# Transformer layer with feed-forward, relative-position attention, and second feed-forward

A Trainium2 kernel in raw Bass for eight cores, and a series of changes to it. Each change is traced through the code, then its result is given.

Python code appends instructions and waits to five queues, one per engine; each compute engine counts completions on its own semaphore (`pe`, `ac`, `ve`, `gm`), and DMAs raise named semaphores by 16. `emit_attn` walks 8 head pairs times 16 query tiles, 128 trips in all. Trip `n` adds content scores to position scores for tile `n`, prepares position scores for tile `n + 2`, and runs transposes and PV matmuls for tile `n - 1`, with the last PV step of tile `n - 2` at `c == 0`. PSUM is cut into fixed banks: `BK_T` takes banks 4 and 5, and `BK_PV` in bank 6 holds both the PV sums and the transposed reciprocals that a scalar copy moves to `RZ`. Tokens such as `rz_tok`, `pv_free`, `t_free` and `pt_free` carry the counts that order each reuse of a buffer.

## The inputs

The reference program's inputs, by name, type and shape, before any split over the cores:

~~~text
L0_attn_x: float32 [8, 2048, 1024]
L0_attn_Wq: float32 [1024, 1024]
L0_attn_bq: float32 [1024]
L0_attn_Wk: float32 [1024, 1024]
L0_attn_bk: float32 [1024]
L0_attn_Wv: float32 [1024, 1024]
L0_attn_bv: float32 [1024]
L0_attn_Wo: float32 [1024, 1024]
L0_attn_bo: float32 [1024]
L0_attn_rel_table: float32 [2047, 64]
L0_ffn_controller: float32 [1024, 32, 4]
L0_ffn_f1: float32 [1024, 32, 4, 32]
L0_ffn_bias: float32 [32, 4, 32]
L0_ffn_f2: float32 [32, 4, 32, 1024]
~~~

## The kernel

This version passes the check below. Parts that the changes do not touch are left out, as marked.

~~~python
import numpy as np
from contextlib import ExitStack
import concourse.bass as bass
import concourse.mybir as mybir
from concourse.bass_utils import run_bass_kernel_spmd
from concourse.ap import AP
F32 = mybir.dt.float32
AF = mybir.ActivationFunctionType
ALU = mybir.AluOpType
AX = mybir.AxisListType
S = 2048
DM = 1024
NPAIR = 8
NT = 16
NES = 128
TG = 32
FF = 32
NG = 64
QW = 2175
SCRW = 52736
DO_FFN1 = True
DO_ATTN = True
DO_FFN2 = True
DBG = ""
class Bld:
    ENGS = ("sync", "gpsimd", "tensor", "vector", "scalar")
    def __init__(self, nc, stack):
        self.nc = nc
        self.stack = stack
        self.th = {e: [] for e in self.ENGS}
        self.sems = {}
        self.cnt = {}
    def sem(self, name):
        self.sems[name] = self.stack.enter_context(self.nc.semaphore(name))
        self.cnt[name] = 0
    def wait(self, eng, semname, val):
        if val is None or val <= 0:
            return
        s = self.sems[semname]
        self.th[eng].append(lambda e, s=s, v=val: e.wait_ge(s, v))
    def op(self, eng, fn, inc=None, n=1):
        if inc is None:
            self.th[eng].append(fn)
            return None
        self.cnt[inc] += n
        s = self.sems[inc]
        self.th[eng].append(lambda e, fn=fn, s=s, n=n: fn(e).then_inc(s, n))
        return self.cnt[inc]
    def dma(self, eng, out, in_, inc):
        return self.op(eng, lambda e, o=out, i=in_: e.dma_start(out=o, in_=i),
                       inc=inc, n=16)
def build_nc():
    nc = bass.Bass("TRN2", target_bir_lowering=False)
    x = nc.dram_tensor("x", [S, DM], F32, kind="ExternalInput").ap()
    wqt = nc.dram_tensor("wqt", [DM, DM], F32, kind="ExternalInput").ap()
    wkt = nc.dram_tensor("wkt", [DM, DM], F32, kind="ExternalInput").ap()
    wvt = nc.dram_tensor("wvt", [DM, DM], F32, kind="ExternalInput").ap()
    wot = nc.dram_tensor("wot", [DM, DM], F32, kind="ExternalInput").ap()
    bqs = nc.dram_tensor("bqs", [128, 8], F32, kind="ExternalInput").ap()
    bks = nc.dram_tensor("bks", [128, 8], F32, kind="ExternalInput").ap()
    bvrep = nc.dram_tensor("bvrep", [128, DM], F32, kind="ExternalInput").ap()
    borep = nc.dram_tensor("borep", [128, DM], F32, kind="ExternalInput").ap()
    gttd = nc.dram_tensor("gttd", [128, 2047], F32, kind="ExternalInput").ap()
    ctrlc = nc.dram_tensor("ctrlc", [128, 1024], F32, kind="ExternalInput").ap()
    f1r = nc.dram_tensor("f1r", [DM, NES * FF], F32, kind="ExternalInput").ap()
    f1b = nc.dram_tensor("f1b", [1, NES * FF], F32, kind="ExternalInput").ap()
    f1brep = nc.dram_tensor("f1brep", [32, NES * FF], F32, kind="ExternalInput").ap()
    f2r = nc.dram_tensor("f2r", [NES * FF, DM], F32, kind="ExternalInput").ap()
    identh = nc.dram_tensor("identh", [128, 128], F32, kind="ExternalInput").ap()
    tie4h = nc.dram_tensor("tie4h", [128, 128], F32, kind="ExternalInput").ap()
    out = nc.dram_tensor("out", [S, DM], F32, kind="ExternalOutput").ap()
    xs1 = nc.dram_tensor("xs1", [S, DM], F32).ap()
    xs2 = nc.dram_tensor("xs2", [S, DM], F32).ap()
    aofm = nc.dram_tensor("aofm", [DM, S], F32).ap()
    qsl = nc.dram_tensor("qsl", [3 * 256, QW], F32).ap()
    itb = nc.dram_tensor("itb", [NES * NG, DM], F32).ap()
    hsc = nc.dram_tensor("hsc", [S, DM], F32).ap()
    with ExitStack() as stack:
        SCR = stack.enter_context(nc.sbuf_tensor("SCR", [128, SCRW], F32))
        IDENT = stack.enter_context(nc.sbuf_tensor("IDENT", [128, 128], F32))
        TIE4 = stack.enter_context(nc.sbuf_tensor("TIE4", [128, 128], F32))
        EPS = stack.enter_context(nc.sbuf_tensor("EPS", [128, 1], F32))
        PS = stack.enter_context(nc.psum_tensor("PS", [128, 4096], F32))
        P0 = PS[:, 0:2560]
        P1 = PS[:, 2560:3584]
        P2 = PS[:, 3584:4096]
        b = Bld(nc, stack)
        for s_ in ("ld", "sx", "so", "fla", "flb", "fba", "fbb", "fbc", "fbd",
                   "gm", "qwa", "qwb", "qwc", "gra", "grb", "grc",
                   "iwa", "iwb", "rha", "rhb", "xta", "xtb", "aow",
                   "hw", "hr", "lxa", "lxb", "lxc", "lxd",
                   "rga", "rgb", "rgc", "rgd", "rhc", "rhd",
                   "xsa", "xsb", "wka", "wva", "wqa", "aox", "sp",
                   "pe", "ac", "ve"):
            b.sem(s_)
        DMA_SEMS = ("ld", "sx", "so", "fla", "flb", "fba", "fbb", "fbc", "fbd",
                    "qwa", "qwb", "qwc",
                    "gra", "grb", "grc", "iwa", "iwb", "rha", "rhb",
                    "xta", "xtb", "aow", "hw", "hr", "lxa", "lxb", "lxc", "lxd",
                    "rga", "rgb", "rgc", "rgd", "rhc", "rhd",
                    "xsa", "xsb", "wka", "wva", "wqa", "aox", "sp")
        def barrier(eng):
            for s_ in DMA_SEMS + ("gm", "pe", "ac", "ve"):
                b.wait(eng, s_, b.cnt[s_])
        def scr(lo, hi, p0=0, p1=128):
            return SCR[p0:p1, lo:hi]
        GTT = 0
        CT = 4096
        BVR = 5120
        BOR = 6144
        BQ = 7168
        BK = 7176
        STT = 7184
        ONES = 7264
        SMALL = 7280
        XA = 7296
        HBASE = XA + 16384
        TAIL = HBASE + 16384
        assert TAIL + 8448 <= SCRW
        b.dma("sync", SCR[:, CT:CT + 1024], ctrlc[:, :], "ld")
        b.dma("sync", SCR[:, BVR:BVR + 1024], bvrep[:, :], "ld")
        b.dma("sync", SCR[:, BOR:BOR + 1024], borep[:, :], "ld")
        b.dma("sync", SCR[:, BQ:BQ + 8], bqs[:, :], "ld")
        b.dma("sync", SCR[:, BK:BK + 8], bks[:, :], "ld")
        b.dma("sync", IDENT[:, :], identh[:, :], "ld")
        b.dma("sync", TIE4[:, :], tie4h[:, :], "ld")
        consts_ld = b.cnt["ld"]
        b.op("gpsimd", lambda e: e.memset(EPS[:, :], 1e-5), inc="gm", n=1)
        b.op("gpsimd", lambda e: e.memset(scr(ONES, ONES + 64, 0, 1), 1.0),
             inc="gm", n=1)
        consts_gp = b.cnt["gm"]
        def emit_ln(src_hbm, mode):
            barrier("sync")
            LXS = ("lxa", "lxb", "lxc", "lxd")
            lx_ld = []
            for ch in range(4):
                src_ap = AP(src_hbm.tensor, src_hbm.offset + 512 * DM * ch,
                            [[DM, 128], [128 * DM, 4], [1, DM]])
                lx_ld.append(b.dma("sync",
                                   AP(SCR[:, :].tensor, XA + 4096 * ch,
                                      [[SCRW, 128], [DM, 4], [1, DM]]),
                                   src_ap, LXS[ch]))
            vsum = 0
            for ch in range(4):
                b.wait("vector", LXS[ch], lx_ld[ch])
                vsum = b.op("vector",
                            lambda e, ch=ch: e.reduce_sum(
                                scr(STT + 4 * ch, STT + 4 * ch + 4),
                                AP(SCR[:, :].tensor, XA + 4096 * ch,
                                   [[SCRW, 128], [DM, 4], [1, DM]]),
                                axis=AX.X),
# ... lines 152 to 162 left out
            vmean = b.op("vector",
                         lambda e: e.tensor_scalar(
                             scr(STT + 32, STT + 48), scr(STT, STT + 16),
                             1.0 / DM, None, ALU.mult),
                         inc="ve")
            b.wait("vector", "ve", vmean)
            vmsq = b.op("vector",
                        lambda e: e.tensor_tensor(
                            scr(SMALL, SMALL + 16), scr(STT + 32, STT + 48),
                            scr(STT + 32, STT + 48), ALU.mult),
                        inc="ve")
            b.wait("vector", "ac", acs)
# ... lines 175 to 241 left out
        def emit_ffn(src_hbm, dst_hbm, h_ve):
            PRMP = XA + 0
            HFM = XA + 8192
            STG = XA + 8192
            INT = XA + 9216
            ITS = XA + 9728
# ... lines 248 to 252 left out
            XT = XA + 10240
            DS = HBASE + 8192
# ... lines 255 to 363 left out
            def load_f2(j):
                if j >= len(es_seq):
                    return
                slot = j % 4
                b.wait("sync", "pe", f2_rd[slot])
                f2_ld[slot] = b.dma(
                    "sync", scr(F2S[slot], F2S[slot] + 1024, 0, 32),
                    f2r[32 * es_seq[j]:32 * es_seq[j] + 32, :], F2SEM[slot])
# ... lines 372 to 377 left out
            NPK = len(es0_seq)
# ... lines 379 to 408 left out
            for gh in range(2):
                for grp in range(2):
# ... lines 411 to 534 left out
                    def emit_tail(st):
# ... lines 536 to 557 left out
                        for e4 in range(4):
# ... lines 559 to 593 left out
                            ac_hist[f2_idx] = acv
                            b.wait("gpsimd", "ac", acv)
                            gp_prev_it[its2] = b.dma(
                                "gpsimd",
# ... lines 598 to 617 left out
            b.wait("sync", "ve", b.cnt["ve"])
            b.wait("gpsimd", "pe", b.cnt["pe"])
            b.wait("gpsimd", "ve", b.cnt["ve"])
            b.wait("scalar", "pe", b.cnt["pe"])
            b.wait("scalar", "ve", b.cnt["ve"])
            b.wait("tensor", "ve", b.cnt["ve"])
            RHSS = (RHS2, RHS2 + 4096, DS, DS + 4096)
            RSEM_S = ("rha", "rhb", "rhc", "rhd")
            RSEM_G = ("rga", "rgb", "rgc", "rgd")
            def load_rhs(t):
                slot = t % 4
                lasts = [0, 0]
                for a in range(4):
                    g = 4 * t + a
                    src = AP(itb.tensor, g * DM, [[NG * DM, 128], [1, DM]])
                    eng = "sync" if a % 2 == 0 else "gpsimd"
                    sem = RSEM_S[slot] if a % 2 == 0 else RSEM_G[slot]
                    lasts[a % 2] = b.dma(eng,
                                         SCR[:, RHSS[slot] + 1024 * a:
                                             RHSS[slot] + 1024 * (a + 1)],
                                         src, sem)
                return lasts
            def load_xt(t, slot):
                return b.dma("scalar",
                             SCR[:, XT + 1024 * slot:XT + 1024 * (slot + 1)],
                             src_hbm[128 * t:128 * (t + 1), :],
                             "xsa" if slot == 0 else "xsb")
            pre_rhs = [load_rhs(0), load_rhs(1), load_rhs(2)]
            pre_xt = [load_xt(0, 0)]
# ... lines 647 to 650 left out
            for t in range(NT):
                if t + 3 < NT:
                    if t >= 1:
                        b.wait("sync", "pe", pesc_hist[t - 1])
                        b.wait("gpsimd", "pe", pesc_hist[t - 1])
                    pre_rhs.append(load_rhs(t + 3))
                if t + 1 < NT:
# ... lines 658 to 677 left out
                b.wait("vector", "pe", pesc_hist[t])
                b.wait("vector", "xsa" if t % 2 == 0 else "xsb", pre_xt[t])
                vres_hist[t] = b.op("vector",
                                    lambda e, t=t: e.scalar_tensor_tensor(
# ... lines 682 to 684 left out
                                        SCR[:, XT + 1024 * (t % 2):
                                            XT + 1024 * (t % 2) + 1024],
                                        ALU.mult, ALU.add),
                                    inc="ve")
                b.wait("sync", "ve", vres_hist[t])
                if t >= 1:
                    b.wait("sync", "so", st_hist[t - 1])
                st_last = b.dma("sync", dst_hbm[128 * t:128 * (t + 1), :],
                                SCR[:, XT + 1024 * (t % 2):
                                    XT + 1024 * (t % 2) + 1024], "so")
                st_hist[t] = st_last
            return st_last
        def emit_attn(src_hbm, dst_hbm, hfm_ve):
            NEG = -3.0e38
            GT, AOT, BO2 = 0, 2048, 0
            PT = (3072, 4096)
            WQ, WK, WV = 6144, 46208, 47232
            SR = (XA, XA + 4096, XA + 8192)
            QT = XA + 12288
            KT = (TAIL + 2048, XA + 14336)
            VT = (TAIL + 4096, TAIL)
            QS = (TAIL + 8192, TAIL + 9472, TAIL + 10752)
            WO = TAIL + 2048
            AOF = HBASE
            XT = SR[2]
            MX, NM, ZZ, BQS = STT, STT + 16, STT + 32, STT + 48
            RZ, RB = TAIL + 12032, TAIL + 12160
            NIT = 16 * NPAIR
            BK_Q, BK_C, BK_T, BK_PV, BK_PJ = 0, 1024, 2048, 3072, 3584
            def ap(off, dims, p0=0, np_=128):
                return AP(SCR[:, :].tensor, p0 * SCRW + off, [[SCRW, np_]] + dims)
            def pap(off, dims, p0=0, np_=128):
                return AP(PS[:, :].tensor, PS[:, :].offset + p0 * 4096 + off,
                          [[4096, np_]] + dims)
            def wt(eng, *toks):
                for t in toks:
                    if t is not None:
                        b.wait(eng, t[0], t[1])
            SEM = {"tensor": "pe", "scalar": "ac", "vector": "ve", "gpsimd": "gm"}
            def do(eng, fn, sig=True):
                if not sig:
                    b.op(eng, fn)
                    return None
                return (SEM[eng], b.op(eng, fn, inc=SEM[eng]))
            def dma(eng, out, in_, sem):
                return (sem, b.dma(eng, out, in_, sem))
            def mm(out, lhsT, rhs, start, stop, sig=False, tr=False):
                if tr:
                    return do("tensor", lambda e: e.matmul(
                        out, lhsT, rhs, start=start, stop=stop,
                        is_transpose=True), sig)
                return do("tensor", lambda e: e.matmul(
                    out, lhsT, rhs, start=start, stop=stop), sig)
            before = [(s_, b.cnt[s_]) for s_ in ("pe", "ac", "ve", "gm")]
            wt("tensor", ("ve", hfm_ve))
            wt("scalar", ("ve", hfm_ve), ("pe", b.cnt["pe"]))
            wt("vector", ("pe", b.cnt["pe"]))
            wt("gpsimd", *before)
            wt("sync", *before)
            def load_w(src, off, p, sem):
                return dma("sync", ap(off, [[128, 8], [1, 128]]),
                           AP(src.tensor, 128 * p,
                              [[DM, 128], [128 * DM, 8], [1, 128]]), sem)
            w_k = load_w(wkt, WK, 0, "wka")
            w_v = load_w(wvt, WV, 0, "wva")
            w_q = load_w(wqt, WQ, 0, "wqa")
            gt_ld = dma("sync", ap(GT, [[1, 2047]]), gttd[:, :], "ld")
            wt("vector", ("ld", b.cnt["ld"]))
            bq_tok = do("vector", lambda e: e.tensor_scalar(
                scr(BQS, BQS + 8), scr(BQ, BQ + 8), 0.125, None, ALU.mult))
            wt("scalar", bq_tok)
            state = {"pj": None, "q": [None] * 4, "k": [None, None],
                     "v": [None, None], "wk": w_k, "wv": w_v, "wq": w_q}
            def proj_qk_piece(p, dst, woff, bof, scale, wtok, nb, part):
                if part == 0:
                    wt("tensor", wtok, state["pj"])
                tok = None
                for m in (2 * part, 2 * part + 1):
                    tok = mm(PS[:, BK_PJ:BK_PJ + 512],
                             ap(woff + 128 * m, [[1, 128]]),
                             ap(HBASE + 2048 * m + 512 * nb, [[1, 512]]),
                             m == 0, m == 7, sig=(m == 7))
                if part < 3:
                    return None
                wt("scalar", tok)
                state["pj"] = do("scalar", lambda e: e.activation(
                    ap(dst + 512 * nb, [[1, 512]]), PS[:, BK_PJ:BK_PJ + 512],
                    AF.Identity, bias=scr(bof + p, bof + p + 1), scale=scale))
                return tok
            def proj_v_piece(p, c):
                wt("tensor", state["wv"] if c == 0 else None, state["pj"])
                tok = None
                for m in range(8):
                    tok = mm(PS[:, BK_PJ:BK_PJ + 128],
                             ap(HBASE + 2048 * m + 128 * c, [[1, 128]]),
                             ap(WV + 128 * m, [[1, 128]]),
                             m == 0, m == 7, sig=(m == 7))
                wt("vector", tok)
                state["pj"] = do("vector", lambda e: e.tensor_tensor(
                    ap(VT[p % 2] + 128 * c, [[1, 128]]),
                    PS[:, BK_PJ:BK_PJ + 128],
                    ap(BVR + 128 * p, [[1, 128]]), ALU.add))
                return tok
            def pieces_k(p):
                for nb in range(4):
                    for part in range(4):
                        def piece(nb=nb, part=part):
                            tok = proj_qk_piece(p, KT[p % 2], WK, BK, 1.0,
                                                state["wk"], nb, part)
                            if tok:
                                state["k"][p % 2] = state["pj"]
                            if tok and nb == 3 and p + 1 < NPAIR:
                                wt("sync", tok)
                                state["wk"] = load_w(wkt, WK, p + 1, "wka")
                        yield piece
            def pieces_v(p):
                for c in range(NT):
                    def piece(c=c):
                        tok = proj_v_piece(p, c)
                        state["v"][p % 2] = state["pj"]
                        if c == NT - 1 and p + 1 < NPAIR:
                            wt("sync", tok)
                            state["wv"] = load_w(wvt, WV, p + 1, "wva")
                    yield piece
            def pieces_q(p, nbs):
                for nb in nbs:
                    for part in range(4):
                        def piece(nb=nb, part=part):
                            tok = proj_qk_piece(p, QT, WQ, BQS, 0.125, state["wq"],
                                                nb, part)
                            if tok:
                                state["q"][nb] = state["pj"]
                            if tok and nb == 3 and p + 1 < NPAIR:
                                wt("sync", tok)
                                state["wq"] = load_w(wqt, WQ, p + 1, "wqa")
                        yield piece
            def window(q):
                if q <= 7:
                    return 0, 1151 + 128 * q, 896 - 128 * q
                return 128 * q - 896, 3071 - 128 * q, 0
# ... lines 825 to 845 left out
            QSSEM = ("qwa", "qwb", "qwc")
            def emit_qr(n, ci):
                p, q = n // 16, n % 16
                ch = qr_chunks(q)
                if ci >= len(ch):
                    return
                o, wd, g, special = ch[ci]
                wt("tensor", state["q"][q // 4], qr_free[0], gt_ld)
                tok = None
                for h in range(2):
                    tok = mm(pap(BK_Q + 512 * h, [[1, wd]]),
                             ap(QT + 128 * q, [[1, 128]], 64 * h, 64),
                             ap(GT + g, [[1, wd]], 64 * h, 64),
                             True, True, sig=(h == 1))
                slot = nqs[0] % 3
                nqs[0] += 1
                fill_first = special and q >= 8
                base = QS[slot] + (128 if fill_first else 0)
                wt("scalar", tok, qs_free[slot])
                ev = do("scalar", lambda e: e.activation(
                    ap(base, [[640, 2], [1, wd]]),
                    pap(BK_Q, [[512, 2], [1, wd]]), AF.Copy, scale=1.0))
                if special:
                    col = 0 if fill_first else wd - 1
                    fo = QS[slot] if fill_first else QS[slot] + wd
                    ev = do("scalar", lambda e: e.activation(
                        ap(fo, [[640, 2], [1, 128]]),
                        pap(BK_Q + col, [[512, 2], [0, 128]]),
                        AF.Copy, scale=1.0))
                qr_free[0] = ev
                od, wdd = o, wd
                if special:
                    wdd = wd + 128
                    od = o - 128 if fill_first else o
                wt("sync", ev)
                if n >= 3 and ci == 0:
                    wt("sync", rd_tok[n - 3])
                qs_free[slot] = dma(
                    "sync",
                    AP(qsl.tensor, (n % 3) * 256 * QW + od,
                       [[QW, 128], [128 * QW, 2], [1, wdd]]),
                    ap(QS[slot], [[640, 2], [1, wdd]]), QSSEM[slot])
                wr_tok.setdefault(n, []).append(qs_free[slot])
            def band(q):
                lo = max(0, 128 * (q - 8))
                hi = min(S, 128 * (q + 9))
                return lo, hi
            RDSEM = ("gra", "grb", "grc")
            def emit_rd(n):
                q = n % 16
                lo, hi = band(q)
                wt("gpsimd", *wr_tok[n])
                if n >= 3:
                    wt("gpsimd", t_done[n - 3])
                rd_tok[n] = dma(
                    "gpsimd",
                    ap(SR[n % 3] + lo, [[2048, 2], [1, hi - lo]]),
                    AP(qsl.tensor, (n % 3) * 256 * QW + 127 + lo,
                       [[QW - 1, 128], [128 * QW, 2], [1, hi - lo]]),
                    RDSEM[n % 3])
            c_free = [None, None]
            sc_tok = {}
            def sr(n, off, dims, h=None):
                if h is None:
                    return ap(SR[n % 3] + off, [[2048, 2]] + dims)
                return ap(SR[n % 3] + 2048 * h + off, dims)
            def emit_content(n, step):
                p, q = n // 16, n % 16
                c = 3 - step if q <= 7 else step
                wt("tensor", state["q"][q // 4], state["k"][p % 2], c_free[0])
                for h in range(2):
                    tok = mm(PS[:, BK_C + 512 * h:BK_C + 512 * (h + 1)],
                             ap(QT + 128 * q, [[1, 128]], 64 * h, 64),
                             ap(KT[p % 2] + 512 * c, [[1, 512]], 64 * h, 64),
                             True, True, sig=(h == 1))
                lo, hi = band(q)
                j0, j1 = 512 * c, 512 * (c + 1)
# ... lines 923 to 930 left out
                add = None
                for (a0, a1, cc) in parts:
                    far = sc_tok.get(n)
                    if cc is None and far is not None and a0 <= far[0] < a1:
                        wt("vector", far[1])
                    w = a1 - a0
                    in1 = (sr(n, a0, [[1, w]]) if cc is None
                           else sr(n, cc, [[0, w]]))
                    add = do("vector", lambda e, a0=a0, w=w, in1=in1:
                             e.tensor_tensor(
                                 sr(n, a0, [[1, w]]),
                                 pap(BK_C + a0 - j0, [[512, 2], [1, w]]),
                                 in1, ALU.add))
                    if cc is not None:
                        sc_tok[n] = (cc, add)
                c_free[0] = add
                wt("vector", add)
                return do("vector", lambda e: e.reduce_max(
                    ap(MX + 8 * (n % 2) + step, [[4, 2]]),
                    sr(n, j0, [[1, 512]]), axis=AX.X))
            p_tok = {}
            z_tok = {}
            rz_tok = [None]
            pv_free = [None]
            def emit_softmax(n, red):
                wt("vector", red)
                nm = NM + 2 * (n % 2)
                red = do("vector", lambda e: e.tensor_reduce(
                    ap(nm, [[1, 2]]),
                    ap(MX + 8 * (n % 2), [[4, 2], [1, 4]]),
                    axis=AX.X, op=ALU.max, negate=True))
                wt("scalar", red)
                zc = ZZ + 4 * (n % 2)
                for h in range(2):
                    p_tok[(n, h)] = do("scalar", lambda e, h=h: e.activation(
                        sr(n, 0, [[1, 2048]], h), sr(n, 0, [[1, 2048]], h),
                        AF.Exp, bias=scr(nm + h, nm + h + 1), scale=1.0,
                        accum_out=scr(zc + h, zc + h + 1)))
            def emit_recip(n):
                zc = ZZ + 4 * (n % 2)
                wt("vector", p_tok[(n, 1)])
                z_tok[n] = do("vector", lambda e: e.reciprocal(
                    ap(RB, [[64, 2], [1, 64]]), ap(zc, [[1, 2], [0, 64]])))
            def emit_rz(n):
                wt("tensor", z_tok[n], pv_free[0], rz_tok[0])
                tok = mm(PS[:, BK_PV + 128:BK_PV + 256], ap(RB, [[1, 128]]),
                         IDENT[:, :], True, True, sig=True, tr=True)
                wt("scalar", tok, pv_free[0])
                rz_tok[0] = do("scalar", lambda e: e.activation(
                    ap(RZ, [[1, 128]]), PS[:, BK_PV + 128:BK_PV + 256],
                    AF.Copy, scale=1.0))
            t_free = [None]
            pt_free = [None, None]
            pt_tok = {}
            def emit_t(n, g):
                wt("tensor", t_free[0])
                tok = None
                for h in range(2):
                    wt("tensor", p_tok[(n, h)])
                    for k in range(4):
                        tok = mm(PS[:, BK_T + 512 * h + 128 * k:
                                    BK_T + 512 * h + 128 * (k + 1)],
                                 sr(n, 512 * g + 128 * k, [[1, 128]], h),
                                 IDENT[:, :], True, True,
                                 sig=(h == 1 and k == 3), tr=True)
                t_done[n] = tok
                slot = g % 2
                eng = "vector" if g in (0, 3) else "scalar"
                wt(eng, tok, pt_free[slot])
                if eng == "vector":
                    t_free[0] = do("vector", lambda e: e.tensor_copy(
                        ap(PT[slot], [[1, 1024]]), PS[:, BK_T:BK_T + 1024]))
                else:
                    t_free[0] = do("scalar", lambda e: e.activation(
                        ap(PT[slot], [[1, 1024]]), PS[:, BK_T:BK_T + 1024],
                        AF.Copy, scale=1.0))
                pt_tok[(n, g)] = t_free[0]
            ao_tok = [None, None]
            last_ao = [None]
            def emit_pv(n, g):
                p, q = n // 16, n % 16
                wt("tensor", pt_tok[(n, g)], state["v"][p % 2])
                if g == 0:
                    wt("tensor", rz_tok[0])
                tok = None
                for k in range(4):
                    kc = 4 * g + k
                    for h in range(2):
                        tok = mm(pap(BK_PV, [[1, 128]], 64 * h, 64),
                                 ap(VT[p % 2] + 128 * kc + 64 * h, [[1, 64]]),
                                 ap(PT[g % 2] + 512 * h + 128 * k, [[1, 128]]),
                                 kc == 0, kc == 15,
                                 sig=(k == 3 and h == 1))
                pt_free[g % 2] = tok
                if g == 3:
                    slot = (n // 4) % 2
                    wt("vector", tok)
                    wt("vector", rz_tok[0])
                    if q % 4 == 0:
                        wt("vector", ao_tok[slot])
                    pv_free[0] = do("vector", lambda e: e.tensor_tensor(
                        ap(AOT + 512 * slot + 128 * (q % 4), [[1, 128]]),
                        PS[:, BK_PV:BK_PV + 128],
                        ap(RZ, [[1, 128]]), ALU.mult))
                    if q % 4 == 3:
                        wt("gpsimd", pv_free[0])
                        ao_tok[slot] = dma(
                            "gpsimd",
                            AP(aofm.tensor, 128 * p * S + 512 * (q // 4),
                               [[S, 128], [1, 512]]),
                            ap(AOT + 512 * slot, [[1, 512]]),
                            "aow" if slot == 0 else "aox")
                        last_ao[0] = ao_tok[slot]
            for piece in [*pieces_k(0), *pieces_q(0, range(4)), *pieces_v(0)]:
                piece()
            for n in (0, 1):
                for ci in range(4):
                    emit_qr(n, ci)
                emit_rd(n)
            queue = []
            for n in range(NIT):
                p, q = n // 16, n % 16
                if q == 0:
                    queue = []
                    if p > 0:
                        queue += pieces_q(p, (3,))
                    if p + 1 < NPAIR:
                        queue += pieces_k(p + 1)
                        queue += pieces_v(p + 1)
                        queue += pieces_q(p + 1, range(3))
                    done = 0
                if n >= 1 and n + 1 < NIT:
                    emit_rd(n + 1)
                for c in range(4):
                    mx = emit_content(n, c)
                    if n + 2 < NIT:
                        emit_qr(n + 2, c)
                    if c == 3:
                        emit_softmax(n, mx)
                    if c == 0 and n >= 1:
                        emit_recip(n - 1)
                    target = max(-(-len(queue) * (4 * q + c + 1) // 64),
                                 min(len(queue), 4 * q + c + 1, 4))
                    while done < target:
                        queue[done]()
                        done += 1
                    if c == 0:
                        if n >= 2:
                            emit_pv(n - 2, 3)
                    elif n >= 1:
                        emit_pv(n - 1, c - 1)
                    if n >= 1:
                        emit_t(n - 1, c)
                        if c == 0:
                            emit_rz(n - 1)
            emit_pv(NIT - 2, 3)
            emit_recip(NIT - 1)
            emit_rz(NIT - 1)
            for g in range(4):
                emit_t(NIT - 1, g)
                emit_pv(NIT - 1, g)
            wt("sync", ("pe", b.cnt["pe"]), ("ac", b.cnt["ac"]),
               ("ve", b.cnt["ve"]), ao_tok[0], ao_tok[1], *qs_free)
            aof_ld = []
            wo_ld = None
            for m in range(8):
                wo_ld = dma("sync", ap(WO + 1024 * m, [[1, 1024]]),
                            wot[128 * m:128 * (m + 1), :], "sx")
            bo_ld = dma("sync", ap(BO2, [[1, 1024]]), borep[:, :], "ld")
            aof_ld = None
            for m in range(8):
                aof_ld = dma("sync", ap(AOF + 2048 * m, [[1, 2048]]),
                             aofm[128 * m:128 * (m + 1), :], "lxa")
            xt_ld = [None] * NT
            st_tok = [None] * NT
            XSEM = ("xta", "xtb")
            SSEM = ("so", "sp")
            for t in range(2):
                xt_ld[t] = dma("sync", ap(XT + 1024 * t, [[1, 1024]]),
# ... lines 1110 to 1113 left out
            for t in range(NT):
# ... lines 1115 to 1117 left out
                for nb in range(2):
                    for m in range(8):
                        tok = mm(PS[:, ob + 512 * nb:ob + 512 * (nb + 1)],
                                 ap(AOF + 2048 * m + 128 * t, [[1, 128]]),
                                 ap(WO + 1024 * m + 512 * nb, [[1, 512]]),
                                 m == 0, m == 7, sig=(nb == 1 and m == 7))
                xo = XT + 1024 * (t % 2)
                wt("vector", tok, xt_ld[t])
                o_free[t % 2] = do("vector", lambda e, xo=xo, ob=ob: e.tensor_tensor(
                    ap(xo, [[1, 1024]]), PS[:, ob:ob + 1024],
                    ap(xo, [[1, 1024]]), ALU.add))
                wt("vector", o_free[t % 2])
                y = do("vector", lambda e, xo=xo: e.tensor_tensor(
                    ap(xo, [[1, 1024]]), ap(xo, [[1, 1024]]),
                    ap(BO2, [[1, 1024]]), ALU.add))
# ... lines 1133 to 1141 left out
            c_ld = dma("sync", SCR[:, CT:CT + 1024], ctrlc[:, :], "ld")
            for eng in ("vector", "tensor"):
                wt(eng, c_ld)
            return st_tok[NT - 1]
        for eng in ("vector", "scalar", "tensor", "gpsimd"):
            b.wait(eng, "ld", consts_ld)
        cur = x
        if DBG in ("ln", "lnfm"):
            hv = emit_ln(x, "tok" if DBG == "ln" else "fm")
            barrier("sync")
            for t in range(NT):
# ... lines 1153 to 1155 left out
            b.wait("sync", "so", b.cnt["so"])
            emit_block_end = True
        else:
            emit_block_end = False
        if not emit_block_end and DO_FFN1:
            hv = emit_ln(x, "tok")
            emit_ffn(x, xs1, hv)
            cur = xs1
        if not emit_block_end and DO_ATTN:
            hv = emit_ln(cur, "fm")
            emit_attn(cur, xs2 if DO_FFN2 else out, hv)
# ... lines 1167 to 1180 left out
        b.wait("sync", "so", b.cnt["so"])
        b.wait("sync", "sp", b.cnt["sp"])
        with nc.Block() as block:
            @block.sync
            def _(sync):
                for f in b.th["sync"]:
                    f(sync)
            @block.gpsimd
            def _(gpsimd):
                for f in b.th["gpsimd"]:
                    f(gpsimd)
            @block.tensor
            def _(tensor):
                for f in b.th["tensor"]:
                    f(tensor)
            @block.vector
            def _(vector):
                for f in b.th["vector"]:
                    f(vector)
            @block.scalar
            def _(scalar):
                for f in b.th["scalar"]:
                    f(scalar)
    return nc
def _host_prep(inputs):
# ... lines 1206 to 1225 left out
    g["tie4h"] = np.broadcast_to(np.tile(tie, 4), (128, 128))
# ... lines 1227 to 1229 left out
def kernel(**inputs):
    xfull = np.ascontiguousarray(np.asarray(inputs["L0_attn_x"], dtype=np.float32))
    shards = [np.ascontiguousarray(xfull[i]) for i in range(8)]
    shared = _host_prep(inputs)
    nc = build_nc()
    in_maps = [dict(shared, x=shards[i]) for i in range(8)]
    res = run_bass_kernel_spmd(nc, in_maps, core_ids=list(range(8)))
    outs = [np.asarray(r["out"]) for r in res.results]
    return np.stack(outs, axis=0).astype(np.float32)
~~~

## The check

Each version is built for the chip and then run in the instruction-level simulator with its race detector on. The run must end, and the outputs must be finite and agree with the reference within bounds. A version can fail by a data race (a PSUM bank conflict among them), a semaphore race, a deadlock, NaN or inf, wrong values, a read of memory that it has not written, or a refusal by the build. The simulator fills memory that was never written with NaN and refuses most reads of bytes that still belong to an earlier tile.

## Change 1, to the kernel above

~~~diff
--- before.py
+++ after.py
@@ -73,6 +73,7 @@
     xs2 = nc.dram_tensor("xs2", [S, DM], F32).ap()
     aofm = nc.dram_tensor("aofm", [DM, S], F32).ap()
     qsl = nc.dram_tensor("qsl", [3 * 256, QW], F32).ap()
+    zdr = nc.dram_tensor("zdr", [4, 128], F32).ap()
     itb = nc.dram_tensor("itb", [NES * NG, DM], F32).ap()
     hsc = nc.dram_tensor("hsc", [S, DM], F32).ap()
     with ExitStack() as stack:
@@ -91,6 +92,7 @@
                    "hw", "hr", "lxa", "lxb", "lxc", "lxd",
                    "rga", "rgb", "rgc", "rgd", "rhc", "rhd",
                    "xsa", "xsb", "wka", "wva", "wqa", "aox", "sp",
+                   "zwa", "zwb", "zra", "zrb",
                    "pe", "ac", "ve"):
             b.sem(s_)
         DMA_SEMS = ("ld", "sx", "so", "fla", "flb", "fba", "fbb", "fbc", "fbd",
@@ -98,7 +100,8 @@
                     "gra", "grb", "grc", "iwa", "iwb", "rha", "rhb",
                     "xta", "xtb", "aow", "hw", "hr", "lxa", "lxb", "lxc", "lxd",
                     "rga", "rgb", "rgc", "rgd", "rhc", "rhd",
-                    "xsa", "xsb", "wka", "wva", "wqa", "aox", "sp")
+                    "xsa", "xsb", "wka", "wva", "wqa", "aox", "sp",
+                    "zwa", "zwb", "zra", "zrb")
         def barrier(eng):
             for s_ in DMA_SEMS + ("gm", "pe", "ac", "ve"):
                 b.wait(eng, s_, b.cnt[s_])
@@ -708,7 +711,7 @@
             AOF = HBASE
             XT = SR[2]
             MX, NM, ZZ, BQS = STT, STT + 16, STT + 32, STT + 48
-            RZ, RB = TAIL + 12032, TAIL + 12160
+            RZ = (TAIL + 12032, TAIL + 12160)
             NIT = 16 * NPAIR
             BK_Q, BK_C, BK_T, BK_PV, BK_PJ = 0, 1024, 2048, 3072, 3584
             def ap(off, dims, p0=0, np_=128):
@@ -949,9 +952,8 @@
                     ap(MX + 8 * (n % 2) + step, [[4, 2]]),
                     sr(n, j0, [[1, 512]]), axis=AX.X))
             p_tok = {}
-            z_tok = {}
-            rz_tok = [None]
-            pv_free = [None]
+            zr_tok = {}
+            zw_tok = {}
             def emit_softmax(n, red):
                 wt("vector", red)
                 nm = NM + 2 * (n % 2)
@@ -968,17 +970,23 @@
                         accum_out=scr(zc + h, zc + h + 1)))
             def emit_recip(n):
                 zc = ZZ + 4 * (n % 2)
-                wt("vector", p_tok[(n, 1)])
-                z_tok[n] = do("vector", lambda e: e.reciprocal(
-                    ap(RB, [[64, 2], [1, 64]]), ap(zc, [[1, 2], [0, 64]])))
-            def emit_rz(n):
-                wt("tensor", z_tok[n], pv_free[0], rz_tok[0])
-                tok = mm(PS[:, BK_PV + 128:BK_PV + 256], ap(RB, [[1, 128]]),
-                         IDENT[:, :], True, True, sig=True, tr=True)
-                wt("scalar", tok, pv_free[0])
-                rz_tok[0] = do("scalar", lambda e: e.activation(
-                    ap(RZ, [[1, 128]]), PS[:, BK_PV + 128:BK_PV + 256],
-                    AF.Copy, scale=1.0))
+                wt("vector", p_tok[(n, 1)], zw_tok.get(n - 2))
+                r = do("vector", lambda e: e.reciprocal(
+                    scr(zc + 2, zc + 4), scr(zc, zc + 2)))
+                wt("sync", r, zr_tok.get(n - 2))
+                for h in range(2):
+                    zw_tok[n] = dma(
+                        "sync", AP(zdr.tensor, 256 * (n % 2) + 128 * h,
+                                   [[1, 128], [1, 1]]),
+                        scr(zc + 2 + h, zc + 3 + h),
+                        "zwa" if n % 2 == 0 else "zwb")
+                wt("gpsimd", zw_tok[n], ao_done.get(n - 2))
+                for h in range(2):
+                    zr_tok[n] = dma(
+                        "gpsimd", ap(RZ[n % 2], [[1, 128]], 64 * h, 64),
+                        AP(zdr.tensor, 256 * (n % 2) + 128 * h,
+                           [[0, 64], [1, 128]]),
+                        "zra" if n % 2 == 0 else "zrb")
             t_free = [None]
             pt_free = [None, None]
             pt_tok = {}
@@ -995,7 +1003,7 @@
                                  sig=(h == 1 and k == 3), tr=True)
                 t_done[n] = tok
                 slot = g % 2
-                eng = "vector" if g in (0, 3) else "scalar"
+                eng = "vector" if g % 2 == 0 else "scalar"
                 wt(eng, tok, pt_free[slot])
                 if eng == "vector":
                     t_free[0] = do("vector", lambda e: e.tensor_copy(
@@ -1005,13 +1013,15 @@
                         ap(PT[slot], [[1, 1024]]), PS[:, BK_T:BK_T + 1024],
                         AF.Copy, scale=1.0))
                 pt_tok[(n, g)] = t_free[0]
+            pv_free = [None]
             ao_tok = [None, None]
+            ao_done = {}
             last_ao = [None]
             def emit_pv(n, g):
                 p, q = n // 16, n % 16
                 wt("tensor", pt_tok[(n, g)], state["v"][p % 2])
                 if g == 0:
-                    wt("tensor", rz_tok[0])
+                    wt("tensor", pv_free[0])
                 tok = None
                 for k in range(4):
                     kc = 4 * g + k
@@ -1025,13 +1035,14 @@
                 if g == 3:
                     slot = (n // 4) % 2
                     wt("vector", tok)
-                    wt("vector", rz_tok[0])
+                    wt("vector", zr_tok[n])
                     if q % 4 == 0:
                         wt("vector", ao_tok[slot])
                     pv_free[0] = do("vector", lambda e: e.tensor_tensor(
                         ap(AOT + 512 * slot + 128 * (q % 4), [[1, 128]]),
                         PS[:, BK_PV:BK_PV + 128],
-                        ap(RZ, [[1, 128]]), ALU.mult))
+                        ap(RZ[n % 2], [[1, 128]]), ALU.mult))
+                    ao_done[n] = pv_free[0]
                     if q % 4 == 3:
                         wt("gpsimd", pv_free[0])
                         ao_tok[slot] = dma(
@@ -1067,7 +1078,7 @@
                         emit_qr(n + 2, c)
                     if c == 3:
                         emit_softmax(n, mx)
-                    if c == 0 and n >= 1:
+                    if c == 1 and n >= 1:
                         emit_recip(n - 1)
                     target = max(-(-len(queue) * (4 * q + c + 1) // 64),
                                  min(len(queue), 4 * q + c + 1, 4))
@@ -1081,11 +1092,8 @@
                         emit_pv(n - 1, c - 1)
                     if n >= 1:
                         emit_t(n - 1, c)
-                        if c == 0:
-                            emit_rz(n - 1)
             emit_pv(NIT - 2, 3)
             emit_recip(NIT - 1)
-            emit_rz(NIT - 1)
             for g in range(4):
                 emit_t(NIT - 1, g)
                 emit_pv(NIT - 1, g)
~~~

The PE transpose of the reciprocals gives way to a round trip through the DRAM tensor `zdr` into a two-slot `RZ`, and the `PT` copies alternate engines by `g % 2`. Two things are to be checked: whether the waits on `pv_free[0]` cover every read of the `BK_PV` bank before new matmuls, and whether `zw_tok`, `zr_tok` and `ao_done` order each reuse of `zdr` and `RZ`.

In the changed tile loop and its tail bank 6 has one reader, the multiply in `emit_pv(n, 3)`; the transpose and copy at `BK_PV + 128` are gone. `emit_pv(n - 1, 3)` is appended at `c == 0` of trip `n + 1` and leaves its vector count in `pv_free[0]`. `emit_pv(n, 0)`, at `c == 1` (both in the tail for tile 127), waits on that count before the first matmul, and steps 1 to 3 only accumulate. Every read is covered. The `PT` copies still wait on `pt_free[slot]` whichever engine runs them.

`zdr` has 512 words, two slots of 256. A tile's two writes share a semaphore, and `zw_tok[n]` is the count after the second, so the `gpsimd` loads see both landed. A slot is rewritten only after `zr_tok.get(n - 2)`, its source columns only after `zw_tok.get(n - 2)`, and `RZ[n % 2]` only after `ao_done.get(n - 2)`. That last token is set in trip `n`, and `emit_recip(n)` runs in trip `n + 1`, or in the tail for tile 127. Partitions `64 * h` to `64 * h + 63` receive head `h`'s 128 reciprocals, and the multiply waits on `zr_tok[n]`. Each wait names work already queued, so no circle forms.

Verdict: it passes the check.

Result: the version passed the check.

## Change 2, to the kernel above

~~~diff
--- before.py
+++ after.py
@@ -1005,13 +1005,14 @@
                         ap(PT[slot], [[1, 1024]]), PS[:, BK_T:BK_T + 1024],
                         AF.Copy, scale=1.0))
                 pt_tok[(n, g)] = t_free[0]
+            pv_free = [None]
             ao_tok = [None, None]
             last_ao = [None]
             def emit_pv(n, g):
                 p, q = n // 16, n % 16
                 wt("tensor", pt_tok[(n, g)], state["v"][p % 2])
                 if g == 0:
-                    wt("tensor", rz_tok[0])
+                    wt("tensor", pv_free[0])
                 tok = None
                 for k in range(4):
                     kc = 4 * g + k
~~~

The list `pv_free` is bound again before `emit_pv`, and at `g == 0` the tensor queue waits on `pv_free[0]` in place of `rz_tok[0]`. Two things are to be checked: whether `emit_rz` and `emit_pv` share one `pv_free` list when called, and whether the scalar read of `PS[:, BK_PV + 128:BK_PV + 256]` ends before the first PV matmul writes that bank.

`emit_rz` and `emit_pv` are nested functions that look up `pv_free` in `emit_attn` when they are called. Their calls stand in the `for n in range(NIT)` loop and the tail, after both bindings. They share the second list.

At `c == 0` of trip 1, `emit_rz(0)` queues a scalar copy out of `PS[:, BK_PV + 128:BK_PV + 256]`. At `c == 1`, `emit_pv(0, 0)` queues its first matmul into columns 3072 to 3199, the same bank 6. Its waits are `pt_tok[(0, 0)]` and `state["v"]`, both vector counts, and `pv_free[0]`, still `None`, which `wt` skips.

The scalar tokens that the tensor queue meets earlier at `c == 1` are all older than the copy: `state["q"]` and `state["k"]` come from the prologue, `qr_free[0]` from an evacuation queued before `emit_rz(0)`. One projection piece runs there (target 5, 4 done), and its `state["pj"]` dates from trip 0. Nothing makes the matmul follow the copy, so PE can write bank 6 during the scalar read.

Verdict: it fails with a data race.

Result: the version failed with a data race.

~~~text
PsumBankConflict: PSUM bank conflict (core 0): PE WRITE(PS) and the earlier Activation READ(PS) both use PSUM bank 6, partitions 0-31, and nothing orders them: the earlier instruction is Activation instruction #333 and engine PE is only synchronized with Activation instructions through #332. Two engines may not access one 2048-byte PSUM bank within the same 32-partition quadrant at the same time, reads included and whether or not their bytes overlap (here partitions 0-127 on Activation and 0-63 on PE): the bank is one single-ported RAM per partition and the hardware does not arbitrate. On trn2 the NEFF runs to completion and NRT reports TRAINIUM_NC_ERROR_TYPE_PSUM_COLLISION (NRT_EXEC_COMPLETED_WITH_ERR, code 1004), a colliding read can return corrupted data and a colliding Activation or DVE write is mostly dropped; measured for every pairing of a PE write, an Activation read or write and a DVE read or write in one block, clean across quadrants and across banks. Order the two with a semaphore wait, or put them on different banks. (neuron-cc's scheduler fences such pairs, in a pass concourse does not run; Tile serializes the accesses to each PSUM bank.)
[cut]
~~~

## Change 3, to the kernel above

~~~diff
--- before.py
+++ after.py
@@ -983,10 +983,9 @@
             pt_free = [None, None]
             pt_tok = {}
             def emit_t(n, g):
-                wt("tensor", t_free[0])
+                wt("tensor", p_tok[(n, 0)], p_tok[(n, 1)], t_free[0])
                 tok = None
                 for h in range(2):
-                    wt("tensor", p_tok[(n, h)])
                     for k in range(4):
                         tok = mm(PS[:, BK_T + 512 * h + 128 * k:
                                     BK_T + 512 * h + 128 * (k + 1)],
~~~

In `emit_t`, the tensor queue's waits on `p_tok[(n, 0)]` and `p_tok[(n, 1)]` move ahead of the head loop, in front of the wait on `t_free[0]`. Two things are to be checked: whether each transpose still follows the `Exp` activation that wrote its half of `SR`, and whether `p_tok[(n, 1)]` can be reached without tensor work queued behind the wait.

Head `h`'s four transposes read `sr(n, 512 * g + 128 * k, [[1, 128]], h)`, columns that `Exp` activation `h` wrote in place in `SR[n % 3] + 2048 * h`. The two activations are consecutive scalar operations, so `p_tok[(n, 1)]` is one `ac` count above `p_tok[(n, 0)]`. Both waits now stand before the first of the eight matmuls. Head 1's transposes keep their wait and head 0's get a later one, so each follows its `Exp`. `t_free[0]` also precedes all eight, so `BK_T`'s banks 4 and 5 are free of the previous copy.

`emit_softmax(n)` is appended at `c == 3` of trip `n`, and `emit_t(n, 0)` at `c == 0` of trip `n + 1`, or in the tail for tile 127. `Exp` waits on `red`, which follows the `reduce_max` of `emit_content(n, 3)`, whose matmuls stand ahead of the new wait on the tensor queue. Work ahead of `Exp` on the scalar queue was appended earlier still, and `wt` takes only tokens already returned. The count is therefore reached without any tensor instruction behind the wait.

Verdict: it passes the check.

Result: the version passed the check.
